# A change to a kernel

A Trainium2 kernel in raw Bass. Each change is traced through the code before it is run; then its result is given, and at the end why.

## The inputs

From the reference program:

~~~python
kernel_name = 'mk_vit_tower_cls_d2_tok_img1024_r4_a6e81d'
~~~

The reference program's inputs, by name, type and shape:

~~~text
x: float32 [64, 3, 84, 84]
cls_tok: float32 [1, 1, 256]
L0_tok_pixel_masks: float32 [4, 1, 168, 168]
L0_tok_conv_w: float32 [256, 3, 14, 14]
L0_tok_class_emb: float32 [256]
L0_tok_la_ln_q_g: float32 [256]
L0_tok_la_ln_q_b: float32 [256]
L0_tok_la_wq: float32 [256, 256]
L0_tok_la_ln_kv_g: float32 [256]
L0_tok_la_ln_kv_b: float32 [256]
L0_tok_la_wkv: float32 [256, 512]
L0_tok_la_proj_w: float32 [256, 256]
L0_tok_la_proj_b: float32 [256]
L0_tok_ga_ln_q_g: float32 [256]
L0_tok_ga_ln_q_b: float32 [256]
L0_tok_ga_wq: float32 [256, 256]
L0_tok_ga_ln_kv_g: float32 [256]
L0_tok_ga_ln_kv_b: float32 [256]
L0_tok_ga_wkv: float32 [256, 512]
L0_tok_ga_proj_w: float32 [256, 256]
L0_tok_ga_proj_b: float32 [256]
L0_tok_mod_w: float32 [256, 256]
L0_tok_mod_b: float32 [256]
L0_attn_W_in: float32 [512, 256]
L0_attn_b_in: float32 [512]
L0_attn_W_s: float32 [256, 256]
L0_attn_b_s: float32 [256]
L0_attn_W_o: float32 [256, 256]
L0_attn_b_o: float32 [256]
L0_ffn_weight: float32 [256, 256]
L1_attn_basis_w: float32 [64, 256]
L1_attn_core: float32 [64, 64]
L1_attn_head_residual: float32 [16, 64, 64]
L1_attn_v_w: float32 [256, 256]
L1_attn_v_b: float32 [256]
L1_attn_o_w: float32 [256, 256]
L1_attn_o_b: float32 [256]
L1_ffn_gate_w: float32 [8, 256]
L1_ffn_ln_gamma: float32 [256]
L1_ffn_ln_beta: float32 [256]
L1_ffn_fc1s: float32 [8, 1024, 256]
L1_ffn_b1s: float32 [8, 1024]
L1_ffn_fc2s: float32 [8, 256, 1024]
L1_ffn_b2s: float32 [8, 256]
~~~

## The kernel

This version passes the check below. Parts that the changes do not touch are left out, as marked.

~~~python
from contextlib import ExitStack
import numpy as np
import concourse.bass as bass
from concourse import mybir
F32 = mybir.dt.float32
ALU = mybir.AluOpType
ACT = mybir.ActivationFunctionType
AX = mybir.AxisListType
P = 128
C = 256
KC = C // P
IMAGES, PATCH, SIDE, CS = 64, 14, 6, 3
# ... lines 13 to 91 left out
def build(nc, x_d, convw_d, cols_d, cons_d, tokw_d, layw_d, exp_d, b1_d, b2_d, out):
    ctx = ExitStack()
    with ctx:
# ... lines 95 to 98 left out
        bank = [ctx.enter_context(nc.psum_tensor(f"bank{i}", [P, 512], F32)) for i in range(8)]
# ... lines 100 to 246 left out
        S = {}
# ... lines 248 to 343 left out
        def _(pe):
            mm = pe.matmul
            def keep_warm(b, n):
                for _ in range(n):
                    mm(bank[b][:, 0:C], zeros[:, 0:P], zeros[:, :], start=True, stop=True)
# ... lines 349 to 510 left out
            def global_spread(w):
                pe.wait_ge(s("tail_dve"), tail_dve("gattn", w))
                for m in range(KC):
                    i = mm(tail_1[w][:, m * P:(m + 1) * P], heads8[:, m, :],
                           gattn[:, 2, w * P:(w + 1) * P], start=True, stop=True)
                i.then_inc(s("tail_pe"), 1)
# ... lines 517 to 534 left out
            def turn_x(n, g):
                pe.wait_ge(s(f"xn_ready{g}"), TG * (n + 1))
                for u in range(TG):
                    for k in range(KC):
                        i = pe.transpose(bank[4 * g + 1][:, k * GT + u * TR:k * GT + (u + 1) * TR],
                                         xn[0:TR, TG * g + u, k * P:(k + 1) * P], ident[0:TR, 0:TR])
                i.then_inc(s(f"x_turned{g}"), 1)
# ... lines 542 to 560 left out
            def states(g):
                pe.wait_ge(s("val_ready"), KC * (g + 1))
                for m in range(KC):
                    channels(4 * g, m * GT, lw["w_s"], m * P, val[g], "sv_mm")
            def mix(g):
                pe.wait_ge(s("scan_ready"), g + 1)
                tokens(4 * g + 1, scanT[g], lw["w_o"], "mix_done")
            def ternary(g):
                pe.wait_ge(s(f"xT_ready{g}"), 2)
                pe.wait_ge(s("tern_ready"), 1)
                tokens(4 * g + 2, xT[:, g], lw["tern"], "tern_done")
            def latent_and_v(g):
                pe.wait_ge(s(f"xT_ready{g}"), 3)
                channels(4 * g + 3, 0, lw["basis"], 0, xT[:, g], "lat_done")
                for m in range(KC):
                    channels(4 * g + 2, m * GT, lw["v_w"], m * P, xT[:, g], "v_done")
            def head_products(g):
                pe.wait_ge(s("heads_ready"), 4)
                pe.wait_ge(s("lat_ready"), 2 * (g + 1))
                for i in range(NP2):
                    j, p = i // 2 + NP2 // 2 * (i % 2), i % 2
                    rows = slice(p * R, (p + 1) * R)
                    if j == NP2 - 2:
                        pe.wait_ge(s("vT_ready"), 2 * (g + 1))
                    mm(bank[4 * g + (0, 1, 3, 2)[j // 2]][:, (j % 2) * GT:(j % 2 + 1) * GT],
                       heads[rows, 2 * j:2 * j + 2, :], latD[g][rows, :, p, :], start=True, stop=True)\
                        .then_inc(s("lt_done"), 1)
            def att_scores(g):
                pe.wait_ge(s("lt_act"), 2 * (g + 1))
                pe.wait_ge(s("lt_dve"), 2 * (g + 1))
                for im in range(0, GI, 2):
                    i = mm(bank[4 * g][0:AR, im * 2 * T:(im + 2) * 2 * T],
                           ltT[g][:, im * T:(im + 2) * T, :], latD[g][:, im:im + 2, :, :], start=True, stop=True)
                i.then_inc(s("att_scored"), 1)
# ... lines 595 to 604 left out
            def latent_out(g):
                pe.wait_ge(s("y_ready"), (T - 1) * (g + 1))
                tokens(4 * g, yT[g], lw["o_w"], "lat_out_done")
# ... lines 608 to 613 left out
            keep_warm(7, 4)
# ... lines 615 to 644 left out
            turn(8)
            project_keys(0)
            turn(9)
            conv(15)
            turn(10)
            conv(16)
            turn(11)
            scores(0)
            conv(17)
            scores(1)
            turn(12)
            conv(18)
            turn(13)
            scores(2)
            turn_att(0)
            window_means(1)
            turn(14)
            attend(0)
            scores(3)
            means_major(1)
            turn(15)
            turn_att(1)
            turn(16)
            scores(4)
            turn(17)
            means_back(1)
            queries(1)
            turn(18)
            turn_att(2)
            attend(1)
            project_keys(1)
            turn_att(3)
            attend(2)
            turn_att(4)
            attend(3)
            scores(5)
            attend(4)
            scores(6)
            values(0)
            scores(7)
            local_proj(0)
            turn_att(5)
            scores(8)
            local_major(0)
            attend(5)
            scores(9)
            turn_att(6)
            local_back(0)
            turn_att(7)
            attend(6)
            global_scores(0)
            global_values(0)
            attend(7)
            turn_att(8)
            global_spread(0)
            turn_att(9)
            attend(8)
            global_proj(0)
            attend(9)
            pe.wait_ge(s("masked"), 2 * STEPS)
            tokens_major(0)
            pe.wait_ge(s("masked"), 2 * STEPS)
            values(1)
            keep_warm(4, 1)
            local_proj(1)
            turn_x(0, 0)
            local_major(1)
            ternary_mean()
            val_in(0, 0)
            local_back(1)
            val_in(0, 1)
            global_scores(1)
# ... lines 717 to 766 stand in the diff
            turn_x(3, 0)
            gate_scores(0)
            keep_warm(3, 3)
            latent_out(1)
            keep_warm(3, 7)
            turn_x(3, 1)
            keep_warm(3, 1)
            gate_scores(1)
            pe.wait_ge(s("halved"), G)
            for t in range(UT):
                i = pe.transpose(bank[5][:, t * E8:(t + 1) * E8], val8[:, t * P:(t + 1) * P], ident[0:E8, 0:E8])
            i.then_inc(s("vals_turned"), 1)
            keep_warm(3, 14)
            pe.wait_ge(s("top"), 2 * TOP_ROUNDS)
            for t in range(UT):
                i = pe.transpose(bank[4][:, t * E8:(t + 1) * E8], work8[1][:, t * P:(t + 1) * P],
                                 ident[0:E8, 0:E8])
            i.then_inc(s("marks_turned"), 1)
            pe.wait_ge(s("valT_ready"), 1)
            pe.wait_ge(s("top"), 2 * TOP_ROUNDS + 1)
            rank = bank[5][0:P, 0:UT * E8].rearrange("p (t e) -> p t e", e=E8)
            mm(rank, upto[0:P, 0:P], maskT[0:P, 0:UT, :], start=True, stop=False, skip_group_check=True)
            mm(rank[:, 1, :], every[0:P, 0:P], maskT[0:P, 0, :], start=False, stop=False, skip_group_check=True)
            pe.wait_ge(s("top"), 2 * TOP_ROUNDS + UT - 1)
            mm(rank[:, 2:UT, :], every[0:P, 0:P], maskT[0:P, UT:, :], start=False, stop=True,
               skip_group_check=True).then_inc(s("ranked"), 1)
            pe.wait_ge(s("moved"), 16 * MOVES)
            def gather(part):
                for t in range(UT):
                    pe.wait_ge(s("picked"), UT * part + t + 1)
                    for k in range(KC):
                        i = mm(bank[gather_bank[part] + k][:, 0:TOK // 2], xh2u[:, t, k * P:(k + 1) * P],
                               pick[0:P, t, part * HE:(part + 1) * HE, 0:CAP], start=(t == 0), stop=(t == UT - 1))
                i.then_inc(s("gathered"), 1)
            def turn_weights(q):
                if q == 2:
                    pe.wait_ge(s("ysT_dve"), 2)
                    pe.wait_ge(s("ysT_act"), 2)
                for t in range(UT):
                    pe.wait_ge(s("weighted"), UT * (q // 2) + t + 1)
                    i = pe.transpose(bank[4 + q][:, t * P:(t + 1) * P], wpick[0:P, t, 2 * q:2 * q + 2, :],
                                     ident)
                i.then_inc(s("wpick_turned"), 1)
            def hidden(q):
                for side in range(2):
                    e = 2 * q + side
                    if e < 2 * NDESK:
                        pe.wait_ge(s("experts_in"), 16 * 2 * EARLY)
                    else:
                        pe.wait_ge(s("last_w1_in"), 32)
                pe.wait_ge(s("ysT_dve"), q // 2 + 1)
                pe.wait_ge(s("ysT_act"), q // 2 + 1)
                if q >= 1:
                    pe.wait_ge(s("hid_biased"), 2 * q)
                for c in range(2):
                    for k in range(KC):
                        for side in range(2):
                            e = 2 * q + side
                            w1 = expert_half(e, 0).rearrange("p (k f) -> p k f", k=KC)
                            i = mm(bank[c][side * SW:(side + 1) * SW, :], ysT[:, k, e, :],
                                   w1[:, k, c * 512:(c + 1) * 512], start=(k == 0), stop=(k == KC - 1))
                    i.then_inc(s("hid_done"), 1)
            def turn_hidden(q):
                for c in range(2):
                    pe.wait_ge(s("hid_ready"), 2 * q + c + 1)
                    if q >= 1:
                        pe.wait_ge(s("hidT_dve" if c == 0 else "hidT_act"), q)
                    for f in range(4):
                        i = pe.transpose(bank[2 + c][:, f * P:(f + 1) * P],
                                         hid[q % 2][:, (4 * c + f) * P:(4 * c + f + 1) * P], ident)
                    i.then_inc(s("hid_turned"), 1)
            def outputs(q):
                if q >= 1:
                    pe.wait_ge(s("opair_ready"), q)
                if 2 * q >= 2 * NDESK:
                    pe.wait_ge(s("last_w2_in"), 32)
                for f in range(FC):
                    if f == 0:
# ... lines 845 to 876 left out
        def _(dve):
# ... lines 878 to 1026 left out
            def global_mix(w):
                sl = slice(w * P, (w + 1) * P)
                dve.wait_ge(s("tail_pe"), tail_pe("gspread", w))
                dve.wait_ge(s("gvT_ready"), w + 1)
                tt(gprod[:, :, sl], tail_1[w][:, 0:C].rearrange("p (k w) -> p k w", k=KC),
                   gvT[:, :, sl], ALU.mult).then_inc(s("g_chain"), 1)
                dve.wait_ge(s("g_chain"), 4 * w + 4)
                dve.tensor_reduce(gaggT[:, :, w * GI:(w + 1) * GI],
                                  gprod[:, :, sl].rearrange("p k (i w) -> p k i w", w=HW), AX.X, ALU.add)\
                    .then_inc(s("tail_dve"), 1)
            def class_out(w):
                dve.wait_ge(s("tail_pe"), tail_pe("gproj", w))
                for m in range(KC):
                    i = ts(h0T[:, m, w * GI:(w + 1) * GI, T - 1], tail_1[w][:, m * GI:(m + 1) * GI],
                           col("gproj_b", m), col("class_emb", m), ALU.add, ALU.add)
                i.then_inc(s("tail_dve"), 1)
# ... lines 1043 to 1054 left out
            def ternary_weight():
                tmp, tmp2 = tern_tmp
                dve.wait_ge(s("w_chain"), 3)
                ts(tmp, flat, w_scale[:, 2:3], w_scale[:, 0:1], ALU.is_lt, ALU.mult).then_inc(s("w_chain"), 1)
                ts(tmp2, flat, w_scale[:, 1:2], w_scale[:, 0:1], ALU.is_gt, ALU.mult).then_inc(s("w_chain"), 1)
                dve.wait_ge(s("w_chain"), 5)
                tt(flat, tmp2, tmp, ALU.subtract).then_inc(s("tern_ready"), 1)
            def norm_stats(n, g, src=None):
                src = h if src is None else src
                if n == 4:
                    dve.wait_ge(s("shift_ready"), G + g + 1)
                if n == 0:
                    dve.wait_ge(s("h0_ready"), g + 1)
                for u in range(TG):
                    dve.bn_stats(t_st[0:TR, TG * g + u, 0:6], src[0:TR, TG * g + u, :]).then_inc(s(f"t_bn{g}"), 1)
                for u in range(TG):
                    dve.wait_ge(s(f"t_bn{g}"), TG * n + u + 1)
                    dve.bn_aggr(t_mv[0:TR, TG * g + u, :], t_st[0:TR, TG * g + u, :]).then_inc(s(f"t_mv_ready{g}"), 1)
            def norm(n, g, src=None, dst=None):
                src, dst = (h if src is None else src), (xn if dst is None else dst)
                dve.wait_ge(s(f"t_rs_ready{g}"), n + 1)
                if 1 <= n < 4:
                    dve.wait_ge(s(f"x_turned{g}"), n)
                for u in range(TG):
                    t = TG * g + u
                    ts(dst[0:TR, t, :], src[0:TR, t, :], t_mv[0:TR, t, 0:1], t_rs[0:TR, t:t + 1],
                       ALU.subtract, ALU.mult).then_inc(s(f"xn_ready{g}"), 1)
# ... lines 1082 to 1108 left out
            def add_gated(g):
# ... lines 1110 to 1112 left out
                norm_stats(1, g)
            def add_ternary(g):
                add_to_h(g, 4 * g + 2, h, "tern_done", g + 1)
                dve.wait_ge(s(f"h_ready{g}"), 2)
                norm_stats(2, g)
            def latents_out(g):
                dve.wait_ge(s("cleared"), g + 1)
                dve.wait_ge(s("lat_done"), g + 1)
                for p in range(2):
                    dve.tensor_copy(latD[g][p * R:(p + 1) * R, :, p, :],
                                    bank[4 * g + 3][p * R:(p + 1) * R, 0:GT].rearrange("p (i t) -> p i t", t=T))\
                        .then_inc(s("lat_ready"), 1)
            def heads_out(g):
                for n in range(2):
                    dve.wait_ge(s("lt_done"), NP2 * g + (3, 4)[n])
                    b = 4 * g + (0, 3)[n]
                    dve.tensor_copy(ltT[g][:, :, 4 * n:4 * n + 2].rearrange("p n j -> p j n"),
                                    bank[b][:, 0:2 * GT].rearrange("p (j n) -> p j n", j=2)).then_inc(s("lt_dve"), 1)
# ... lines 1131 to 1134 left out
            def att_shift(g):
                dve.wait_ge(s("att_scored"), g + 1)
                flat_a = att[0][g].rearrange("q i b p t -> q i (b p t)")
                tt(flat_a, a4(bank[4 * g][0:AR, 0:2 * GT]),
                   causal.unsqueeze(1).to_broadcast([AR, GI // 2, 4 * T]), ALU.add).then_inc(s("att_chain"), 1)
                dve.wait_ge(s("att_chain"), 3 * g + 1)
                dve.tensor_reduce(st(0, g), a3(0, g), AX.X, ALU.max).then_inc(s("att_chain"), 1)
                dve.wait_ge(s("att_chain"), 3 * g + 2)
                tt(a3(1, g), a3(0, g), bc(st(0, g)), ALU.subtract).then_inc(s("att_chain"), 1)
            def att_norm(g):
                dve.wait_ge(s("att_exp"), g + 1)
                dve.tensor_reduce(st(1, g), a3(1, g), AX.X, ALU.add).then_inc(s("att_sum"), 1)
                dve.wait_ge(s("att_sum"), 3 * g + 1)
                dve.reciprocal(st(2, g), st(1, g)).then_inc(s("att_sum"), 1)
                dve.wait_ge(s("att_sum"), 3 * g + 2)
                tt(a3(0, g), a3(1, g), bc(st(2, g)), ALU.mult).then_inc(s("att_sum"), 1)
            def weigh(g, t):
                y4 = yT[g].rearrange("p k (i t) -> p k i t", t=T)
                v4 = vT[g].rearrange("p k (i t) -> p k i t", t=T)
                dve.wait_ge(s("vT_ready"), KC * (g + 1))
                dve.wait_ge(s("spread_done"), T * g + t + 1)
                i = (T - 1) * g + t - 1
                if t and i >= RING:
                    dve.wait_ge(s("y_ready"), i - RING + 1)
                sp_ = bank[4 * g + 1 + t % 3][:, 0:KC * GT].rearrange("p (k n) -> p k n", k=KC)
                sp_ = sp_[:, :, 0:GI * (t + 1)].rearrange("p k (i u) -> p k i u", u=t + 1)
                tt(product(i, t) if t else y4[:, :, :, 0:1], sp_, v4[:, :, :, 0:t + 1], ALU.mult)\
                    .then_inc(s("y_mul"), 1)
            def product(i, t):
                return prod[i % RING][:, 0:KC * GI * (t + 1)].rearrange("p (k i u) -> p k i u", k=KC, u=t + 1)
            def sum_keys(g, t):
                dve.wait_ge(s("y_mul"), T * g + t + 1)
                dve.tensor_reduce(yT[g].rearrange("p k (i t) -> p k i t", t=T)[:, :, :, t],
                                  product((T - 1) * g + t - 1, t), AX.X, ALU.add).then_inc(s("y_ready"), 1)
            def add_mixed(g):
                dve.wait_ge(s("h_biased"), g + 1)
                add_to_h(g, 4 * g, h, "lat_out_done", g + 1)
                dve.wait_ge(s(f"h_ready{g}"), 3)
                norm_stats(3, g)
# ... lines 1174 to 1177 left out
            def twice_normed(g):
                dve.wait_ge(s(f"xn_ready{g}"), 4 * TG)
                norm_stats(4, g, xn)
# ... lines 1181 to 1256 left out
            aggregate(15)
            stats(16)
            ternary_size()
            norm_tile(14)
            masked(0)
            stats(17)
            aggregate(16)
            norm_tile(15)
            masked(1)
            recip(0)
            norm_tile(16)
            recip(1)
            attT(0)
            stats(18)
            aggregate(17)
            masked(2)
            aggregate(18)
            means_out(1)
            norm_tile(17)
            recip(2)
            ctx0(0)
            means_stats(1)
            masked(3)
            means_norm(1)
            masked(4)
            means_affine(1)
            norm_tile(18)
            attT(1)
            queries_apart(1)
            attT(2)
            recip(3)
            recip(4)
            ctx0(1)
            keys_out(1, 0)
            attT(3)
            ctx0(2)
            keys_out(1, 1)
            ctx0(3)
            attT(4)
            masked(5)
            ctx0(4)
            masked(6)
            recip(5)
            agg_out(0)
            masked(7)
            local_out(0)
            attT(5)
            local_stats(0)
            masked(8)
            ctx0(5)
            recip(6)
            recip(7)
            local_norm(0)
            attT(6)
            recip(8)
            masked(9)
            ctx0(6)
            attT(7)
            global_shift(0)
            recip(9)
            ctx0(7)
            global_norm(0)
            attT(8)
            global_mix(0)
            attT(9)
            ctx0(8)
            class_out(0)
            ctx0(9)
            norm_stats(0, 0)
            agg_out(1)
            norm(0, 0)
            local_out(1)
# ... lines 1329 to 1346 stand in the diff
            add_ternary(0)
# ... lines 1348 to 1382 stand in the diff
            sum_keys(1, 4)
            sum_keys(1, 5)
            twice_normed(0)
            halve(0)
            add_mixed(1)
            norm(3, 1)
            twice_normed(1)
            halve(1)
            src = val8
            for r in range(TOP_ROUNDS):
                dve.wait_ge(s("top" if r else "halved"), 2 * r if r else G)
                dve.max(m8[:, r, :], src).then_inc(s("top"), 1)
                dve.wait_ge(s("top"), 2 * r + 1)
                dst = work8[r % 2]
                dve.match_replace(dst, m8[:, r, :], src, -1.0).then_inc(s("top"), 1)
                src = dst
            assert src is work8[1]
            marks = lambda b: b[0:P, 0:UT * E8].rearrange("p (t e) -> p t e", e=E8)
            dve.wait_ge(s("marks_turned"), 1)
            ts(maskT[0:P, 0:UT], marks(bank[4]), 0.0, None, ALU.is_lt).then_inc(s("top"), 1)
            for t in range(2, UT):
                dve.wait_ge(s("top"), 2 * TOP_ROUNDS + t - 1)
                tt(maskT[0:P, UT + t - 2, :], maskT[0:P, (0 if t == 2 else UT + t - 3), :], maskT[0:P, t - 1, :],
                   ALU.add).then_inc(s("top"), 1)
            dve.wait_ge(s("ranked"), 1)
            tt(slotT[0:P], marks(bank[5]), maskT[0:P, 0:UT], ALU.mult).then_inc(s("top"), 1)
            dve.wait_ge(s("top"), 2 * TOP_ROUNDS + UT)
            for part in range(2):
                for t in range(UT):
                    e = slice(part * HE, (part + 1) * HE)
                    tt(pick[0:P, t, e, :], slotT[0:P, t, e].unsqueeze(2).to_broadcast([P, HE, SW]),
                       slots[0:P].unsqueeze(1).to_broadcast([P, HE, SW]), ALU.is_equal).then_inc(s("picked"), 1)
            dve.wait_ge(s("cleared"), 3)
            for part in range(2):
                dve.wait_ge(s("gathered"), part + 1)
                ts(ysT[:, 0, part * HE:(part + 1) * HE, 0:CAP],
                   bank[gather_bank[part]][:, 0:TOK // 2].rearrange("p (e c) -> p e c", e=HE), col("ln_g", 0),
                   col("ln_b", 0), ALU.mult, ALU.add).then_inc(s("ysT_dve"), 1)
            def bias(q):
                for c in range(2):
                    dve.wait_ge(s("hid_done"), 2 * q + c + 1)
                    dve.wait_ge(s(f"b1_in{q % 2}"), 32 * (q // 2 + 1))
                    if q >= 2:
                        dve.wait_ge(s("hid_turned"), 2 * (q - 2) + c + 1)
                    tt(hid[q % 2][:, c * 512:(c + 1) * 512], bank[c][:, :], b1_rows[:, q % 2, c * 512:(c + 1) * 512],
                       ALU.add).then_inc(s("hid_biased"), 1)
            def turned(q):
                dve.wait_ge(s("hid_turned"), 2 * q + 1)
                if q >= 2:
                    dve.wait_ge(s("eo_done"), q - 1)
                dve.tensor_copy(hidT[q % 2][:, 0:4, :].rearrange("p f n -> p (f n)"), bank[2][:, :])\
                    .then_inc(s("hidT_dve"), 1)
            def pair(q):
                dve.wait_ge(s("eo_done"), q + 1)
                if q == 0:
                    dve.wait_ge(s("b2_in"), 16 * E8)
                if q >= 2:
                    dve.wait_ge(s("combined"), UT * (q - 1))
                tt(opair[q % 2], bank[4][:, 0:C], b2_rows[:, q, :], ALU.add).then_inc(s("opair_ready"), 1)
            dve.wait_ge(s("weighted"), 2 * UT)
            bias(0)
            for q in range(E8 // 2):
                dve.wait_ge(s("wpick_turned"), q + 1)
                dve.tensor_copy(wpickT[:, q, :], bank[4 + q][:, 0:TOK]).then_inc(s("wpickT_ready"), 1)
            for q in range(E8 // 2):
                if q + 1 < E8 // 2:
                    bias(q + 1)
                turned(q)
                pair(q)
            dve.wait_ge(s("moved"), 2 * 16 * MOVES)
            for t in range(UT):
                dve.wait_ge(s("combined"), UT * (E8 // 2 - 1) + t + 1)
                tt(baseu[:, t, :], bank[5 + t][:, 0:C], baseu[:, t, :], ALU.add).then_inc(s("out_ready"), 1)
        @block.scalar
        def _(act):
            ac = act.activation
            def copy_pe(t):
                act.wait_ge(s("conv_done"), t + 1)
                if t >= RING:
                    act.wait_ge(s("xhat_ready"), t - (RING - 1))
                ac(pe_sb[t % RING][0:TP], conv_bank[t % 2][0:TP, 0:C], ACT.Copy).then_inc(s("pe_copied"), 1)
# ... lines 1464 to 1513 left out
            def xT_out(n, g):
                act.wait_ge(s(f"x_turned{g}"), n + 1)
                ac(xT[:, g].rearrange("p k n -> p (k n)"), bank[4 * g + 1][:, 0:KC * GT], ACT.Copy)\
                    .then_inc(s(f"xT_ready{g}"), 1)
            def gates(g):
                act.wait_ge(s("bhalf_ready"), 1)
                for m in range(KC):
                    act.wait_ge(s("gate_mm"), KC * (g + 1))
                    ac(gate_t[g][:, m, :], bank[4 * g + 2][:, m * GT:(m + 1) * GT], ACT.Tanh,
                       bias=b_in_half[:, m:m + 1], scale=0.5).then_inc(s("gate_tanh"), 1)
# ... lines 1524 to 1528 left out
            def with_norm(i, g):
                act.wait_ge(s("up_ready"), G * i + g + 1)
                act.wait_ge(s("shift_ready"), G * i + g + 1)
                if i:
                    act.wait_ge(s(f"h_ready{g}"), 3)
                for u in range(TG):
                    t = TG * g + u
                    n = ac(base[0:TR, t, :], h[0:TR, t, :], ACT.Identity, bias=t_dn[0:TR, t:t + 1],
                           scale=t_up[0:TR, t:t + 1])
                n.then_inc(s("base_ready"), 1)
            def v_out(g):
                act.wait_ge(s("v_done"), KC * (g + 1))
                for m in range(KC):
                    ac(vT[g][:, m, :], bank[4 * g + 2][:, m * GT:(m + 1) * GT], ACT.Identity, bias=col("v_b", m))\
                        .then_inc(s("vT_ready"), 1)
            def heads_out(g):
                for n in range(2):
                    act.wait_ge(s("lt_done"), NP2 * g + (7, 8)[n])
                    b = 4 * g + (1, 2)[n]
                    ac(ltT[g][:, :, 4 * n + 2:4 * n + 4].rearrange("p n j -> p j n"),
                       bank[b][:, 0:2 * GT].rearrange("p (j n) -> p j n", j=2), ACT.Copy).then_inc(s("lt_act"), 1)
            def att_exp(g):
                act.wait_ge(s("att_chain"), 3 * (g + 1))
                a1 = att[1][g].rearrange("q i b p t -> q (i b p t)")
                ac(a1, a1, ACT.Exp, scale=R ** -0.5).then_inc(s("att_exp"), 1)
            def gate_out(g):
                act.wait_ge(s("gate_done"), g + 1)
                ac(work8[0][:, g * GT:(g + 1) * GT], bank[4 * g + 2][0:E8, 0:GT], ACT.Tanh)\
                    .then_inc(s("gate_tanh2"), 1)
            groups = range(G)
            copy_pe(0)
            copy_pe(1)
            copy_pe(2)
            copy_pe(3)
            affine(0)
            copy_pe(4)
            copy_pe(5)
            affine(1)
            affine(2)
            copy_pe(6)
            affine(3)
            copy_pe(7)
            copy_pe(8)
            affine(4)
            copy_pe(9)
            affine(5)
            copy_pe(10)
            copy_pe(11)
            affine(6)
            copy_pe(12)
            affine(7)
            copy_pe(13)
            affine(8)
            copy_pe(14)
            keys_out(0, 0)
            affine(9)
            keys_out(0, 1)
            affine(10)
            copy_pe(15)
            copy_pe(16)
            affine(11)
            copy_pe(17)
            expo(0)
            affine(12)
            expo(1)
            copy_pe(18)
            affine(13)
            expo(2)
            affine(14)
            ctx1(0)
            affine(15)
            affine(16)
            expo(3)
            affine(17)
            expo(4)
            affine(18)
            ctx1(1)
            keys_out(1, 0)
            ctx1(2)
            keys_out(1, 1)
            ctx1(3)
            ctx1(4)
            expo(5)
            expo(6)
            expo(7)
            mod_out(0)
            ctx1(5)
            expo(8)
            keys_in(0)
            ctx1(6)
            expo(9)
            global_exp(0)
            values_out(0)
            ctx1(7)
            ctx1(8)
# ... lines 1624 to 1654 stand in the diff
            act.wait_ge(s("vals_turned"), 1)
            ac(valT, bank[5][:, 0:UT * E8].rearrange("p (t e) -> p t e", e=E8), ACT.Copy)\
                .then_inc(s("valT_ready"), 1)
            act.wait_ge(s("cleared"), 3)
            for part in range(2):
                act.wait_ge(s("gathered"), part + 1)
                ac(ysT[:, 1, part * HE:(part + 1) * HE, 0:CAP],
                   bank[gather_bank[part] + 1][:, 0:TOK // 2].rearrange("p (e c) -> p e c", e=HE), ACT.Identity,
                   bias=col("ln_b", 1), scale=col("ln_g", 1)).then_inc(s("ysT_act"), 1)
            def gelu(q):
                for c in range(2):
                    act.wait_ge(s("hid_biased"), 2 * q + c + 1)
                    hc = hid[q % 2][:, c * 512:(c + 1) * 512]
                    ac(hc, hc, ACT.Gelu_apprx_tanh).then_inc(s("hid_ready"), 1)
            gelu(0)
            for q in range(E8 // 2):
                if q + 1 < E8 // 2:
                    gelu(q + 1)
                act.wait_ge(s("hid_turned"), 2 * q + 2)
                if q >= 2:
                    act.wait_ge(s("eo_done"), q - 1)
                ac(hidT[q % 2][:, 4:8, :].rearrange("p f n -> p (f n)"), bank[3][:, :], ACT.Copy)\
                    .then_inc(s("hidT_act"), 1)
        @block.gpsimd
        def _(pool):
            pool.memset(zeros[:, :], 0.0).then_inc(s("constants_set"), 1)
            pool.memset(half, -0.5).then_inc(s("constants_set"), 1)
            pool.memset(eps, EPS).then_inc(s("constants_set"), 1)
            pool.wait_ge(s("constants_set"), 3)
            def rsqrt(var, rs, name, parts=P):
                pool.tensor_tensor(rs, var, half[0:parts, 0:rs.shape[1]], ALU.pow).then_inc(s(name), 1)
            def rs_tile(t):
                j = t % RING
                pool.wait_ge(s("mv_ready"), t + 1)
                if t >= RING:
                    pool.wait_ge(s("xhat_ready"), t - (RING - 1))
                pool.tensor_tensor(a_rs[j][0:TP], a_mv[j][0:TP, 1:2], half[0:TP, 0:1], ALU.pow).then_inc(s("rs_ready"), 1)
            def keep_xhat(t):
                j = t % RING
                pool.wait_ge(s("xhat_ready"), t + 1)
                pool.tensor_copy(xhat_all[0:TP, t, :], xhat[j][0:TP]).then_inc(s("xall_done"), 1)
            core = w_of(layw, LAYW, "core")
            coreT = w_of(layw, LAYW, "coreT")
            n_head = 0
            def head_step(i):
                nonlocal n_head
                n_head += 1
                i.then_inc(s("head_steps"), 1)
                pool.wait_ge(s("head_steps"), n_head)
            def prepare_heads(t):
                if t == 3:
                    pool.wait_ge(s("heads_in"), 16)
                    head_step(pool.tensor_tensor(core, core, coreT, ALU.add))
                    head_step(pool.tensor_scalar(core, core, 0.5 / NH, None, ALU.mult))
                if t in (4, 5):
                    a = 4 * (t - 4)
                    head_step(pool.tensor_tensor(tree[:, a:a + 4, :], heads[:, a:a + 4, :], heads[:, a + 8:a + 12, :], ALU.add))
                if t in (6, 7, 8):
                    n = (4, 2, 1)[t - 6]
                    head_step(pool.tensor_tensor(tree[:, 0:n, :], tree[:, 0:n, :], tree[:, n:2 * n, :], ALU.add))
                if t == 8:
                    head_step(pool.tensor_scalar(tree[:, 0, :], tree[:, 0, :], 1.0 / NH, None, ALU.mult))
                    head_step(pool.tensor_tensor(core, core, tree[:, 0, :], ALU.subtract))
                if 9 <= t < 13:
                    four = heads[:, 4 * (t - 9):4 * (t - 8), :]
                    pool.tensor_tensor(four, four, core.unsqueeze(1).to_broadcast([P, 4, R]), ALU.add)\
                        .then_inc(s("heads_ready"), 1)
            def rs_class():
                pool.wait_ge(s("c_norm"), 2)
                rsqrt(c_mv[0:1, 1:2], c_rs[0:1], "c_rs_ready", parts=1)
            def rs_means(w):
                pool.wait_ge(s("win_mv_ready"), w + 1)
# ... lines 1727 to 1745 left out
            def rs_tokens(n, g):
                sl = slice(TG * g, TG * (g + 1))
                pool.wait_ge(s(f"t_mv_ready{g}"), TG * (n + 1))
                rsqrt(t_mv[0:TR, sl, 1], t_rs[0:TR, sl], f"t_rs_ready{g}", parts=TR)
            def rs_and_shift(n, g, i):
                sl = slice(TG * g, TG * (g + 1))
                rs_tokens(n, g)
                if i:
                    pool.wait_ge(s("base_ready"), G)
                pool.tensor_scalar(t_nm[0:TR, sl], t_mv[0:TR, sl, 0], -1.0, None, ALU.mult).then_inc(s("nm_ready"), 1)
                pool.wait_ge(s(f"t_rs_ready{g}"), n + 1)
                pool.wait_ge(s("nm_ready"), G * i + g + 1)
                pool.tensor_scalar(t_up[0:TR, sl], t_rs[0:TR, sl], 1.0, None, ALU.add).then_inc(s("up_ready"), 1)
                pool.tensor_tensor(t_dn[0:TR, sl], t_nm[0:TR, sl], t_rs[0:TR, sl], ALU.mult)\
                    .then_inc(s("shift_ready"), 1)
# ... lines 1761 to 1773 left out
            def bias_h(g):
                v = h[0:TR, TG * g:TG * (g + 1), :]
                pool.wait_ge(s(f"xn_ready{g}"), 3 * TG)
                pool.tensor_tensor(v, v, w_of(layw, LAYW, "ob_row", parts=TR).unsqueeze(1).to_broadcast([TR, TG, C]),
                                   ALU.add).then_inc(s("h_biased"), 1)
            def clear_latents(g):
                pool.wait_ge(s(f"h_ready{g}"), 1)
                pool.memset(latD[g], 0.0).then_inc(s("cleared"), 1)
            groups = range(G)
            rs_class()
            rs_tile(0)
            rs_tile(1)
            rs_tile(2)
            keep_xhat(0)
            keep_xhat(1)
            keep_xhat(2)
            rs_tile(3)
            rs_tile(4)
            rs_tile(5)
            keep_xhat(3)
            keep_xhat(4)
            keep_xhat(5)
            prepare_heads(3)
            rs_tile(6)
            rs_tile(7)
            keep_xhat(6)
            prepare_heads(4)
            rs_means(0)
            keep_xhat(7)
            prepare_heads(5)
            rs_tile(8)
            rs_tile(9)
            keep_xhat(8)
            prepare_heads(6)
            rs_tile(10)
            keep_xhat(9)
            prepare_heads(7)
            rs_tile(11)
            rs_tile(12)
            keep_xhat(10)
            prepare_heads(8)
            keep_xhat(11)
            prepare_heads(9)
            rs_tile(13)
            keep_xhat(12)
            prepare_heads(10)
            keep_xhat(13)
            prepare_heads(11)
            rs_tile(14)
            rs_tile(15)
            keep_xhat(14)
            prepare_heads(12)
            rs_tile(16)
            keep_xhat(15)
            probs(0)
            keep_xhat(16)
            probs(1)
            rs_tile(17)
            rs_tile(18)
            keep_xhat(17)
            probs(2)
            rs_means(1)
            keep_xhat(18)
            probs(3)
            probs(4)
            probs(5)
            rs_local(0)
            class_tokens()
            probs(6)
            probs(7)
            probs(8)
            probs(9)
# ... lines 1846 to 1860 stand in the diff
            norm_again(0)
            rs_and_shift(3, 1, 1)
            rs_tokens(4, 1)
            norm_again(1)
            pool.memset(ysT, 0.0).then_inc(s("cleared"), 1)
            pool.wait_ge(s("valT_ready"), 1)
            pool.wait_ge(s("picked"), 2 * UT)
            for part in range(2):
                for t in range(UT):
                    e = slice(part * HE, (part + 1) * HE)
                    pool.tensor_tensor(wpick[:, t, e, :], pick[:, t, e, :],
                                       valT[:, t, e].unsqueeze(2).to_broadcast([P, HE, SW]), ALU.mult)\
                        .then_inc(s("weighted"), 1)
def chunked(w):
    w = np.asarray(w)
    return w.reshape(KC, P, -1).transpose(1, 0, 2).reshape(P, -1)
def packed(table, total, parts):
    out = np.zeros((P, total), np.float32)
    for name, a in parts.items():
        at, n = table[name]
        out[:a.shape[0], at:at + n] = a.reshape(a.shape[0], n)
    return out
def twice(w):
    return np.concatenate([w, w], 0)
def constants():
    rows = np.arange(H8 * WT)[:, None] // H8
    mask = np.where(np.arange(TP)[None] // NWIN == rows, 0.0, NEG)
    rows = CUT_A + np.arange(H8 * (WT - CUT_A))[:, None] // H8
    mask_cut = np.where(np.arange(TP)[None] // NWIN == rows, 0.0, NEG)
    at = np.arange(AR)
    im, jt = at // (NP2 * T), at % (NP2 * T)
    late = np.arange(T)[None, None, None] > (jt // NP2)[:, None, None, None]
    other = np.arange(2)[None, :, None, None] != im[:, None, None, None]
    causal = np.where(late | other, NEG, np.zeros((1, 1, 2, 1)))
    chan = np.arange(P)
    spread = (jt[:, None, None, None] == np.arange(T)[None, None, :, None] * NP2 + chan[None, None, None] // HD) \
        & (im[:, None, None, None] == np.arange(2)[None, :, None, None])
    heads8 = np.arange(H8)[:, None, None] == (np.arange(KC)[:, None] * P + chan[None])[None] // DH
    headcol = (np.arange(KC)[None, :, None] * P + chan[:, None, None]) // DH == np.arange(H8)[None, None]
    f = lambda a: np.asarray(a, np.float32)
    return packed(CONS, CONS_N, {
        "ident": f(np.eye(P)),
        "mask": f(mask), "mask_cut": f(mask_cut), "causal": f(causal),
        "slots": f(np.tile(np.arange(1, SW + 1), (P, 1))), "spread": f(spread), "heads8": f(heads8),
        "headcol": f(headcol), "mean": f(np.full((P, P), 1.0 / (C * C))), "upto": f(np.triu(np.ones((P, P)))),
        "all": f(np.ones((P, P)))})
def kernel(**inputs):
    import concourse.bacc as _bacc
    from concourse.bass_utils import run_bass_kernel_spmd as _run
    g = {k: np.asarray(v) for k, v in inputs.items()}
    x = g["x"].reshape(IMAGES, 3, 2, CS, PATCH, 2, CS, PATCH)
    x = x.transpose(1, 4, 7, 0, 2, 5, 3, 6).reshape(PIX, WINDOWS * NWIN)
    full = np.zeros((KX * KP, TILES * TP), np.float32)
    full[:PIX, :WINDOWS * NWIN] = x
    xs = np.zeros((TILES, P, KX, TP), np.float32)
    xs[:, :KP] = full.reshape(KX, KP, TILES, TP).transpose(2, 1, 0, 3)
    cw = np.zeros((KX * KP, C), np.float32)
    cw[:PIX] = g["L0_tok_conv_w"].reshape(C, PIX).T
    cw = np.pad(cw.reshape(KX, KP, C).transpose(1, 0, 2).reshape(KP, KX * C), ((0, P - KP), (0, 0)))
    t = lambda n: g["L0_tok_" + n]
    tokw = packed(TOKW, TOKW_N, {
        "wq": chunked(t("la_wq")), "wkT": chunked(t("la_wkv")[:, :C].T), "wv": chunked(t("la_wkv")[:, C:]),
        "proj": chunked(t("la_proj_w")), "mod": chunked(t("mod_w")), "gwq": chunked(t("ga_wq")),
        "gwkT": chunked(t("ga_wkv")[:, :C].T), "gwv": chunked(t("ga_wkv")[:, C:]),
        "gproj": chunked(t("ga_proj_w"))})
    perm = np.arange(C).reshape(NP2, 2, HD).transpose(1, 0, 2).reshape(-1)
    basis = g["L1_attn_basis_w"].T
    layw = packed(LAYW, LAYW_N, {
        "w_in": chunked(g["L0_attn_W_in"].T), "w_s": chunked(g["L0_attn_W_s"].T),
        "w_o": chunked(g["L0_attn_W_o"].T), "tern": chunked(g["L0_ffn_weight"].T),
        "basis": chunked(np.concatenate([basis, basis], 1)), "v_w": chunked(g["L1_attn_v_w"].T[:, perm]),
        "o_w": chunked(g["L1_attn_o_w"].T[perm]), "gate": chunked(g["L1_ffn_gate_w"].T),
        "heads": twice(g["L1_attn_head_residual"].transpose(1, 0, 2)), "core": twice(g["L1_attn_core"]),
        "coreT": twice(g["L1_attn_core"].T), "bo_row": np.tile(g["L0_attn_b_o"], (P, 1)),
        "ob_row": np.tile(g["L1_attn_o_b"], (P, 1))})
    cols = packed(COLS, COLS_N, {
        "q_g": chunked(t("la_ln_q_g")), "q_b": chunked(t("la_ln_q_b")), "kv_g": chunked(t("la_ln_kv_g")),
# ... lines 1938 to 1956 left out
~~~

## The check

Each version is built for the chip and then run in the instruction-level simulator with its race detector on. The run must end, and the outputs must be finite and agree with the reference within bounds. A version can fail by a data race, a semaphore race, a deadlock, NaN or inf, wrong values, a read of memory that it has not written, or a refusal by the build. The simulator fills memory that was never written with NaN and refuses most reads of bytes that still belong to an earlier tile. The race detector takes semaphore waits and drains, with what follows from them, as order. Queue order serves between TensorE's matmuls and transposes, except in the row-tile case below; on another engine it does not order a compute instruction's write after an earlier compute instruction's read, whatever the distance. It also counts as data races, when nothing orders them, two engines on one PSUM bank and 32-partition quadrant, reads included; two matmuls from different row tiles of one tiling mode into one bank and quadrant; and two Pool instructions in which different Q7 cores both read or both write the same 16 partitions, the cores being counted from each operand's start partition. A wait on an engine's compute instruction covers its earlier compute instructions. Most reads of SBUF or PSUM bytes last written under another tensor's name are refused, padding included.

## Change 1, to the kernel above

~~~diff
--- before.py
+++ after.py
@@ -717,50 +717,49 @@
             global_values(1)
             gate_in(0, 0)
             gate_in(0, 1)
+            global_spread(1)
             states(0)
-            keep_warm(4, 1)
-            global_spread(1)
-            mix(0)
             global_proj(1)
             keep_warm(4, 1)
             tokens_major(1)
             pe.wait_ge(s("val_ready"), KC)
-            keep_warm(3, 4)
-            turn_x(1, 0)
+            mix(0)
+            keep_warm(3, 2)
             turn_x(0, 1)
             keep_warm(3, 1)
             val_in(1, 0)
             val_in(1, 1)
+            turn_x(1, 0)
             gate_in(1, 0)
             gate_in(1, 1)
             states(1)
             ternary(0)
             mix(1)
             pe.wait_ge(s("val_ready"), KC * G)
-            keep_warm(3, 2)
+            keep_warm(3, 4)
             turn_x(2, 0)
             turn_x(1, 1)
+            keep_warm(3, 1)
+            ternary(1)
             latent_and_v(0)
-            ternary(1)
+            keep_warm(7, 1)
+            turn_x(2, 1)
             head_products(0)
+            latent_and_v(1)
+            att_scores(0)
+            head_products(1)
             keep_warm(7, 2)
-            turn_x(2, 1)
-            att_scores(0)
-            latent_and_v(1)
-            head_products(1)
-            keep_warm(3, 1)
+            att_scores(1)
             spread_att(0, 0)
             spread_att(0, 1)
             spread_att(0, 2)
-            att_scores(1)
             spread_att(0, 3)
             spread_att(0, 4)
             spread_att(0, 5)
-            latent_out(0)
-            keep_warm(3, 2)
             spread_att(1, 0)
             spread_att(1, 1)
             spread_att(1, 2)
+            latent_out(0)
             spread_att(1, 3)
             spread_att(1, 4)
             spread_att(1, 5)
@@ -1329,18 +1328,18 @@
             local_stats(1)
             ternary_scale()
             local_norm(1)
+            ternary_weight()
             val_out(0)
-            ternary_weight()
             global_shift(1)
             global_norm(1)
+            global_mix(1)
             gates_out(0)
+            class_out(1)
             scan(0)
-            global_mix(1)
-            class_out(1)
+            norm_stats(0, 1)
             add_gated(0)
-            norm_stats(0, 1)
+            norm(0, 1)
             norm(1, 0)
-            norm(0, 1)
             val_out(1)
             gates_out(1)
             scan(1)
@@ -1348,35 +1347,35 @@
             add_gated(1)
             norm(2, 0)
             norm(1, 1)
+            add_ternary(1)
             latents_out(0)
-            add_ternary(1)
+            norm(2, 1)
             heads_out(0)
-            norm(2, 1)
+            latents_out(1)
             att_shift(0)
-            latents_out(1)
+            heads_out(1)
             att_norm(0)
+            att_shift(1)
             weigh(0, 0)
             weigh(0, 1)
             sum_keys(0, 1)
-            heads_out(1)
             weigh(0, 2)
             weigh(0, 3)
+            att_norm(1)
             sum_keys(0, 2)
             sum_keys(0, 3)
-            att_shift(1)
             weigh(0, 4)
             weigh(0, 5)
-            att_norm(1)
             sum_keys(0, 4)
             sum_keys(0, 5)
             weigh(1, 0)
             weigh(1, 1)
+            sum_keys(1, 1)
             add_mixed(0)
-            norm(3, 0)
             weigh(1, 2)
             weigh(1, 3)
-            sum_keys(1, 1)
             sum_keys(1, 2)
+            norm(3, 0)
             sum_keys(1, 3)
             weigh(1, 4)
             weigh(1, 5)
@@ -1624,31 +1623,31 @@
             ctx1(9)
             tokens_out(0)
             xT_out(0, 0)
+            with_norm(0, 0)
             mod_out(1)
             keys_in(1)
-            gates(0)
             global_exp(1)
             values_out(1)
+            gates(0)
             states_out(0)
-            with_norm(0, 0)
             tokens_out(1)
-            xT_out(1, 0)
             xT_out(0, 1)
             with_norm(0, 1)
+            xT_out(1, 0)
             gates(1)
             states_out(1)
             xT_out(2, 0)
             xT_out(1, 1)
             v_out(0)
+            xT_out(2, 1)
             heads_out(0)
-            xT_out(2, 1)
+            v_out(1)
             att_exp(0)
-            v_out(1)
             heads_out(1)
             att_exp(1)
             xT_out(3, 0)
+            gate_out(0)
             with_norm(1, 0)
-            gate_out(0)
             xT_out(3, 1)
             gate_out(1)
             with_norm(1, 1)
@@ -1846,15 +1845,15 @@
             rs_and_shift(0, 0, 0)
             rs_local(1)
             bias_base(0)
+            rs_and_shift(0, 1, 0)
+            rs_tokens(1, 0)
             clear_latents(0)
-            rs_tokens(1, 0)
-            rs_and_shift(0, 1, 0)
             bias_base(1)
             rs_tokens(2, 0)
             rs_tokens(1, 1)
-            bias_h(0)
             clear_latents(1)
             rs_tokens(2, 1)
+            bias_h(0)
             bias_h(1)
             rs_and_shift(3, 0, 1)
             rs_tokens(4, 0)
~~~

### Trace

1. Hunks in order.
- PE, first part: `global_spread(1)` goes ahead of `states(0)`. `mix(0)` (bank 1) goes after `tokens_major(1)`, and `turn_x(1, 0)` after `val_in(1, 1)`. Warm-up counts on banks 3 and 4 change.
- PE, second part: `ternary(1)` (bank 6) precedes `latent_and_v(0)`. `turn_x(2, 1)` (bank 5) precedes `head_products(0)`, with a `keep_warm(7, 1)` ahead of it. `latent_and_v(1)`, `att_scores(0)`, `head_products(1)`, `keep_warm(7, 2)`, `att_scores(1)` follow in that order. `latent_out(0)` goes after `spread_att(1, 2)`.
- DVE: `ternary_weight`, `global_mix(1)`, `class_out(1)`, `norm_stats(0, 1)`, `add_ternary(1)`, `heads_out(1)`, `att_shift(1)`, `att_norm(1)`, `sum_keys(1, 1)` and others change place.
- ACT: `with_norm`, `gates(0)`, `xT_out`, `v_out(1)`, `gate_out(0)` change place.
- Pool: `rs_and_shift(0, 1, 0)`, `clear_latents`, `bias_h(0)` change place.

2. Does moving `mix(0)` behind `tokens_major(1)` close a cycle? `mix(0)` waits `scan_ready` ≥ 1. DVE reaches `scan(0)` after `global_mix(1)` and `class_out(1)`, whose PE sides, `global_spread(1)` and `global_proj(1)`, stand before `mix(0)`. `turn_x(0, 1)` needs `norm(0, 1)`, behind `add_gated(0)`, which needs `mix(0)`, already issued. No cycle appears in the printed lines.

3. Group 1's `ternary(1)` waits `xT_ready1` ≥ 2, met by `xT_out(1, 1)` after `turn_x(1, 1)`. DVE's `add_ternary(1)` now precedes `latents_out(0)`, and PE issues `ternary(1)` before `latent_and_v(0)`; the orders agree. `turn_x(2, 1)` waits `norm(2, 1)`, which DVE has before `heads_out(0)`. Consistent.

4. Can `head_products(1)` start? It waits `lat_ready` ≥ 4; `latents_out(1)` comes before `att_shift(0)` on DVE and needs `latent_and_v(1)`, already issued. At j = 6 it waits `vT_ready` ≥ 4, from ACT's `v_out(1)`, which follows `heads_out(0)`. Both are reachable, so it runs to its end.

5. Which banks does `head_products(1)` fill? The stores use `bank[4 * g + (0, 1, 3, 2)[j // 2]]`; for g = 1 and the eight products that `heads_out` implies, j = 0, 1 go to bank 4, j = 2, 3 to bank 5, j = 4, 5 to bank 7 and j = 6, 7 to bank 6. Trips: i = 0 is j 0, i = 1 is j 4 (bank 7), i = 3 is j 5 (bank 7), i = 7 is j 7. Thus `lt_done` 12 marks bank 7 complete.

6. Who reads bank 7? DVE's `heads_out(1)` with n = 1 waits `lt_done` ≥ 12 and copies from `b = 4 * g + 3` = 7, columns 0 to 2·GT, all 128 partitions, then adds to `lt_dve`.

7. What does the moved `keep_warm(7, 2)` do? `mm(bank[b][:, 0:C], zeros[:, 0:P], zeros[:, :], start=True, stop=True)` writes zeros over columns 0 to 255 on all partitions, twice, with no wait. It now follows `head_products(1)` immediately. Is an intervening wait on `lt_dve` ≥ 4 present? That wait is in `att_scores(1)`, which comes after the warm-up. The `att_scores(0)` before it asks only for 2. The last PE wait in `head_products(1)` is `vT_ready` ≥ 4, from ACT, which says nothing of DVE's copy out of bank 7.

8. So the matmul write and the DVE read of bank 7, all four quadrants, have no order. The Trainium skill's page on PSUM says a TensorE write and a VectorE read on one bank and quadrant collide, with wrong data. DVE may also still be behind in `att_shift(0)` (which waits `att_scored`), so the zeros could land before the copy and wipe j = 4's product. Formerly the warm-up stood before `latent_and_v(1)`, when bank 7 held no live group 1 data.

9. Remaining places. `keep_warm(7, 1)` comes before `latent_and_v(1)` fills bank 7; earlier users of that bank lie in lines left out. `keep_warm(3, 1)` precedes `latent_and_v(0)` in bank 3. `latent_out(0)` waits `y_ready` ≥ 5 and DVE has finished `sum_keys(0, 5)` by then; `add_mixed(0)` after `sum_keys(1, 1)` needs only spreads issued earlier. `bias_h(0)` after `rs_tokens(2, 1)` needs `norm(2, 1)` statistics, which do not depend on it.

10. Weighing: no deadlock is found in the printed order. The unordered write of bank 7 against `heads_out(1)` holds on every schedule, since no wait separates them. Lost products would also spoil values, but the race detector should report the pair first. The forecast is a data race on PSUM bank 7.

Verdict before the run: it fails with a data race (chance of passing: 3 in 100).

### Result

The version failed with a data race.

~~~text
PsumBankConflict: PSUM bank conflict (core 0): DVE READ(bank7) and the earlier PE WRITE(bank7) both use PSUM bank 7, partitions 0-31, and nothing orders them: the earlier instruction is PE instruction #525 and engine DVE is only synchronized with PE instructions through #519.
Prior Instruction I-927 :  PE Matmult out=[dt.float32@bank7_set:[[512, 128], [1, 256]]] in=[dt.float32@zeros_set:[[256, 128], [1, 256]], dt.float32@zeros_set:[[256, 128], [1, 128]]] start_tensor_calc=True stop_tensor_calc=True tile_size=(128, 128) tile_position=(0, 0) 
Current Instruction I-1891 : DVE TensorCopy wait:S[lt_done]>=12 out=[dt.float32@bench_set+7684:[[12700, 128], [1, 2], [8, 192]]] in=[dt.float32@bank7_set:[[512, 128], [1, 384]]]  update:S[lt_dve]++1
~~~

## Trying a fix

Steps 6 to 8 found this fault. PE #525 (I-927) is a `keep_warm(7, 2)` matmul; I-1891 is `heads_out(1)` reading bank 7 after `lt_done` >= 12, with DVE ordered only through PE #519. The warm-up needs a drained bank: bank 3 is one, by the `lt_dve` >= 2 wait in `att_scores(0)`.

~~~diff
--- before.py
+++ after.py
@@ -749,5 +749,5 @@
             att_scores(0)
             head_products(1)
-            keep_warm(7, 2)
+            keep_warm(3, 2)
             att_scores(1)
             spread_att(0, 0)
~~~

PE has already waited for the DVE copy of bank 3 in `heads_out(0)`, and the next DVE reader of that bank, `weigh(0, 2)`, waits for the later `spread_att(0, 2)`. Bank 7 then stays intact until its copy. No semaphore count or wait changes. The remaining risk is a second fault among the many moved calls, some resting on left-out lines; the printed orders look consistent. Chance of passing: 88 in 100.

The patched version passed the check.

The run confirms that the patched version passes; it was not run on a chip. The patch cures the fault: the zeros now go to a bank whose copy PE has already waited for. It gives up neither the two warm-up matmuls nor their place, and adds no wait. The body of `spread_att` is left out: that `spread_att(0, 2)` fills bank 3 before `weigh(0, 2)` reads it is inferred from the bank and the `spread_done` wait in `weigh`. `keep_warm(7, 2)` behind `att_scores(1)` would also follow the needed wait, with the warm-up later. No hunk was run alone.

## Why change 1 failed

The deciding rule is the checker's, matched by the Trainium skill's page on PSUM: a TensorE write and a VectorE read of one bank and quadrant need order between them. Before the change the two warm-ups stood ahead of `latent_and_v(1)`, so the products that they could meet in bank 7 were not yet written. A chip would be exposed too: the page reports collisions with wrong data, and early zeros would also erase products (not run).

The trace in hindsight. The forecast was right. Step 7 decided it, on the bank map of step 5 and the reader found in step 6. Recounted, one clause is false, without effect on the verdict: step 9 says that `add_mixed(0)` needs only spreads, but it also waits for `h_biased` >= 1 and for `lat_out_done` from `latent_out(0)`. Step 8's lost product, j = 4, is only part of the damage: with 192 columns per product, columns 0 to 255 also reach the first 64 of j = 5.

Step 2 rested partly on left-out lines for `scan` and `add_gated`, and step 9 left earlier bank 7 users open. The failing run settles neither for the whole kernel. The patched version keeps the moved `mix(0)` and the `keep_warm(7, 1)` ahead of `turn_x(2, 1)`, and it passes, which supports both steps.

To carry over. When a dummy matmul that overwrites a PSUM bank is moved, find the bank's last products before it in the quadrants that it writes and their readers, and check that a wait that covers those readers, directly or through other waits, stands on the TensorE queue ahead of the dummy.
